# A change to a kernel

A Trainium2 kernel in raw Bass. Each change is traced through the code before it is run; then its result is given, and at the end why.

## The inputs

From the reference program:

~~~python
kernel_name = 'mk_decoder_preln_d2_seqx_r8_1fea44'
~~~

The reference program's inputs, by name, type and shape:

~~~text
x: float32 [4, 256, 256]
ctx_1024: float32 [4, 256, 128]
L0_attn_Wq: float32 [256, 256]
L0_attn_Wk: float32 [64, 256]
L0_attn_Wv: float32 [64, 256]
L0_attn_Wo: float32 [256, 256]
L0_xattn_in_proj_w: float32 [256, 128]
L0_xattn_conv_w: float32 [256, 1, 4]
L0_xattn_conv_b: float32 [256]
L0_xattn_x_proj_w: float32 [40, 256]
L0_xattn_dt_proj_w: float32 [256, 8]
L0_xattn_dt_proj_b: float32 [256]
L0_xattn_A_log: float32 [256, 16]
L0_xattn_D: float32 [256]
L0_ffn_gate_w: float32 [704, 256]
L0_ffn_up_w: float32 [704, 256]
L0_ffn_down_w: float32 [256, 704]
L0_ffn_gate_s: float32 [704]
L0_ffn_up_s: float32 [704]
L0_ffn_down_s: float32 [256]
L1_attn_w_qkv: float32 [3072, 256]
L1_attn_w_o: float32 [256, 2048]
L1_attn_qn_g: float32 [128]
L1_attn_qn_b: float32 [128]
L1_attn_kn_g: float32 [128]
L1_attn_kn_b: float32 [128]
L1_xattn_in_proj_w: float32 [256, 128]
L1_xattn_conv_w: float32 [256, 4]
L1_xattn_conv_b: float32 [256]
L1_xattn_x_proj_w: float32 [40, 256]
L1_xattn_dt_proj_w: float32 [256, 8]
L1_xattn_dt_proj_b: float32 [256]
L1_xattn_A_log: float32 [256, 16]
L1_xattn_D: float32 [256]
L1_ffn_Wr: float32 [32, 256]
L1_ffn_br: float32 [32]
L1_ffn_W1: float32 [32, 128, 256]
L1_ffn_W2: float32 [32, 256, 128]
L1_ffn_Ws1: float32 [256, 256]
L1_ffn_Ws2: float32 [256, 256]
~~~

## The kernel

This version passes the check below. Parts that the changes do not touch are left out, as marked.

~~~python
from contextlib import ExitStack
import concourse.bass as bass
import numpy as np
from concourse import mybir
F32 = mybir.dt.float32
BF16 = mybir.dt.bfloat16
F32R = mybir.dt.float32r
I32 = mybir.dt.int32
ALU = mybir.AluOpType
ACT = mybir.ActivationFunctionType
AX = mybir.AxisListType
P = 128
B, S, HID = 4, 256, 256
T = B * S
NT = T // P
HC = HID // P
DM, DI, DS, DC, DR = 128, 256, 16, 4, 8
DT = DI // P
# ... lines 19 to 21 left out
NQKV0 = NQK0 + KV0 * D0
# ... lines 23 to 33 left out
SB_LOADS = 4
# ... lines 35 to 38 left out
PK_CW = PK_IN + DI
PK_CB = PK_CW + DC * DI
PK_DB = PK_CB + DT
# ... lines 42 to 46 left out
LAYER_STEPS = 2 * DS
# ... lines 48 to 51 left out
class Chain:
    def __init__(self, eng, sem):
        self.eng, self.sem, self.n = eng, sem, 0
    def step(self, ins):
        self.n += 1
        ins.then_inc(self.sem, 1)
        return self.n
    def wait(self, mark=None):
        self.eng.wait_ge(self.sem, self.n if mark is None else mark)
    def link(self, ins):
        self.step(ins)
        self.wait()
def build(nc, io, out):
    ctx = ExitStack()
    with ctx:
        def sb(name, shape, dt=F32):
            return ctx.enter_context(nc.sbuf_tensor(name, shape, dt))
        def sem(name):
            return ctx.enter_context(nc.semaphore(name))
        X = sb("X", [P, NT, HID])
        H = sb("H", [P, NT, HID])
        hT = sb("hT", [P, HC, T])
        ctxp = sb("ctxp", [P, B, S + DC - 1])
        pkb = sb("pkb", [P, PK_N])
        pk = [pkb, pkb]
        skip = sb("skip", [P, 2, DT])
        dtw = [sb(f"dtw{l}", [DR, DI]) for l in range(2)]
        LW = [pk[l][:, PK_CW:PK_CW + DC * DI].rearrange("p (k n) -> p k n", k=DC) for l in range(2)]
        scan_base = nc.sbuf_base
        DEL = sb("DEL", [P, DT, T])
        DU = sb("DU", [P, DT, T])
        ACC = sb("ACC", [P, DT, T])
        U = ACC
        dA = [sb(f"dA{s}", [P, DT, T]) for s in range(2)]
        hS = [sb(f"hS{s}", [P, DT, T]) for s in range(2)]
        BCb = [sb(f"BCb{s}", [P, 2, HALF]) for s in range(SB_LOADS)]
        def ring(tiles, g):
            k = g % RING
# ... lines 90 to 95 stand in the diff
        MHh, MHl = split("MHh", 2, [P, 2, T]), split("MHl", 3, [P, 2, T])
        Wh, Wl = split("Wh", 4, [P, WRING, 512]), split("Wl", 5, [P, WRING, 512])
        negA = sb("negA", [P, DT * DS])
        cbh = sb("cbh", [P, DT])
        ident = sb("ident", [P, P])
# ... lines 101 to 114 left out
        WB = sb("WB", [P, HC, NQ1 + 2 * NK1])
# ... lines 116 to 124 left out
        def ar(k0, n):
            return arena[:, int(k0 * kb):int(k0 * kb) + n]
        Q0 = ar(0, NT * NQKV0).rearrange("p (t n) -> p t n", t=NT)
# ... lines 128 to 138 left out
        V0 = ar(20, NT * (2 * D0 + 1)).rearrange("p (t n) -> p t n", t=NT)
        rden0 = sb("rden0", [P, 4])
        O0 = tabs[0:D0 + 1, :, :, :].rearrange("p a b c -> p (a b c)")[:, 0:2 * S]
        aT0 = hT
        QK0, QKV0 = Q0[:, :, 0:NQK0], Q0.rearrange("p t (n d) -> p (t n) d", d=D0)
# ... lines 144 to 149 stand in the diff
        ft1 = [ar(28 + 2 * s, 512) for s in range(2)]
        rope1 = ar(32, 8 * D1).rearrange("p (i h d) -> p i h d", i=4, h=2)
        gains = ar(36, 8 * D1).rearrange("p (i d) -> p i d", i=8)
        SQ = ar(0, 1024).rearrange("p (t n) -> p t n", t=2)
# ... lines 154 to 187 left out
        rsum = router(2, NT)
# ... lines 189 to 201 stand in the diff
            job_tr_mm job_tr_copied v_mm v_copied s1_mm s1_max s1_exp s1_rc s1_norm pt1_mm pt1_copied pv1_mm at1_copied o1_mm
            r_bias r_mm r_exp r_tr r_sum r_gate gt_mm gt_copied gate_stored h_hi h_lo_dve h_lo_pool w_hi w_lo
            m_mm m_relu m_sq m_gated m_hid m_hi m_lo m_out m_last out_done""".split()
        s = {n: sem(n) for n in names}
# ... lines 206 to 213 left out
        CONV_BANK = [0, 4]
        ACC_BANK = 6
        FD_BANK = [4, 2]
        @block.sync
# ... lines 218 to 226 stand in the diff
            sp.dma_start(sin0, io["sin0"]).then_inc(ld["rope0"], 16)
            sp.dma_start(identb[:], io["identb"]).then_inc(ld["masks"], 16)
            sp.dma_start(mask0[:], io["mask0"]).then_inc(ld["masks"], 16)
# ... lines 230 to 236 stand in the diff
                sp.dma_start(BCb[g % SB_LOADS][:].rearrange("p r t -> p (r t)"), src).then_inc(ld_bc[g % SB_LOADS], 16)
# ... lines 238 to 252 stand in the diff
            sp.dma_start(rope1, io["rope1"]).then_inc(ld["rope1"], 16)
            sp.dma_start(gains, io["gains"]).then_inc(ld["rope1"], 16)
            sp.dma_start(WB[:], io["wqkv1"]).then_inc(ld["wqkv1"], 16)
            for g in range(LAYER_STEPS, STEPS):
# ... lines 257 to 259 left out
            for i in range(2):
                sp.dma_start(WS[i], io["we"][E + i]).then_inc(ld["shared"], 16)
            sp.dma_start(WRT, io["wrt"]).then_inc(ld["route"], 16)
            sp.dma_start(BR, io["br"]).then_inc(ld["route"], 16)
            for e in range(WRING):
                sp.dma_start(WE[e], io["we"][e]).then_inc(ld_we[e], 16)
# ... lines 266 to 268 left out
            with sp.Fori(1, E // WRING, 1) as i:
                for k in range(WRING):
                    sp.wait_ge(s["m_lo"], WRING * i + (k - WRING + 3))
                    sp.dma_start(WE[k], io["we"][bass.ds(WRING * i + k, 1)].rearrange("a p n -> (a p) n")).then_inc(ld_we[k], 16)
# ... lines 273 to 278 left out
        def _(pool):
            gp = nc.gpsimd
            ch = Chain(pool, s["pool_chain"])
            gp.memset(mhalf[:], -0.5).then_inc(s["init"], 1)
            floor = float(np.exp(np.float32(-SOFTCAP)))
            for i in range(2):
                gp.memset(PT0[i][:, :, 0, W0:S], floor).then_inc(s["pt0_fill"], 1)
                gp.memset(PT0[i][:, :, 1, 0:P], floor).then_inc(s["pt0_fill"], 1)
            pool.wait_ge(s["init"], 1)
            def ln_rstd(L):
                for hf in range(2):
                    z = slice(4 * hf, 4 * hf + 4)
                    pool.wait_ge(s["ln_mv"], NT * L + 4 * hf + 4)
# ... lines 292 to 305 stand in the diff
                for x in range(2):
                    pick = lambda a, y: tb0(a)[:, :, hf, :].rearrange("p b (n d) -> p b n d", d=D0)[:, :, :, 16 * y:16 * y + 16]
# ... lines 308 to 315 stand in the diff
            pool.wait_ge(s["rope0_mean"], 1)
            gp.tensor_tensor(QKV0, QKV0, heads0(st0[:, 0, :]), ALU.subtract).then_inc(s["rope0_rot"], 1)
# ... lines 318 to 329 left out
            for c in range(HC):
                w = WB[:, c, 0:NQ1 + NK1].rearrange("p (h d) -> p h d", d=D1)
                gp.tensor_tensor(w, w, wmean[:, c, :].unsqueeze(2).broadcast_to([P, H1 + KV1, D1]), ALU.add).then_inc(s["w1_centered"], 1)
# ... lines 333 to 344 left out
            def w_low(x, src):
                slot = x % WRING
                gp.tensor_tensor(Wl[:, slot, :], src, Wh[:, slot, :].bitcast(F32), ALU.subtract).then_inc(s["w_lo"], 1)
            def hid_low(p):
                gp.tensor_tensor(MHl[:, p, :], MH[p], MHh[:, p, :].bitcast(F32), ALU.subtract).then_inc(s["m_lo"], 1)
# ... lines 350 to 355 left out
            gp.tensor_tensor(hTl[:, :, z], hT[:, :, z], hTh[:, :, z].bitcast(F32), ALU.subtract).then_inc(s["h_lo_pool"], 1)
# ... lines 357 to 374 left out
        @block.scalar
# ... lines 376 to 409 stand in the diff
                act.wait_ge(s["nega_exp"], l + 1)
# ... lines 411 to 418 stand in the diff
                if g >= RING:
                    act.wait_ge(s["scan_done"], g - RING + 1)
                bands2 = lambda a: a.rearrange("p (b s) -> p b s", b=2)[:, :, 1:S]
                for d in tiles:
                    sc.activation(bands2(ring(dA, g)[:, d, :]), bands2(DEL[:, d, pair(pr)]), ACT.Exp,
                                  scale=negA[:, d * DS + n:d * DS + n + 1]).then_inc(s["da_ready"], 1)
            def y_copy(w):
                act.wait_ge(s["acc_mm"], PAIR_STEPS * (w + 1))
                sc.copy(ACC[:, :, pair(w % 2)], ps[:, ACC_BANK:ACC_BANK + 2, :]).then_inc(s["y_out"], 1)
            def ln_tr_copy(i, halves=(0, 1)):
                for hf in halves:
                    act.wait_ge(s["ln_tr_mm"], 4 * i + 2 * hf + 1)
                    sc.copy(hT[:, 0, 512 * hf:512 * hf + 512], ps[:, TR_BANK[i][hf], :]).then_inc(s["ln_tr_act"], 1)
# ... lines 432 to 444 stand in the diff
                    ssm_da(k)
                    if k == PAIR_STEPS + RING - 1:
# ... lines 447 to 456 stand in the diff
                sc.copy(K40[:, :, g, :].rearrange("p t (r d) -> p t r d", d=D0),
                        Q0[:, :, c:c + D0].unsqueeze(2).broadcast_to([P, NT, 4, D0])).then_inc(s["k4_ready"], 1)
            for g in range(KV0):
                c = NQK0 + D0 * g
                sc.copy(V0[:, :, (D0 + 1) * g:(D0 + 1) * g + D0], Q0[:, :, c:c + D0]).then_inc(s["v0_ready"], 1)
            for i in range(8):
# ... lines 463 to 468 stand in the diff
                sc.copy(aT0[:, 0, 512 * hf:512 * hf + 512], ps[:, 4, :]).then_inc(s["a_tr_act"], 1)
            def pv0_copy(u):
# ... lines 471 to 473 left out
                sc.copy(O0, ps[0:D0 + 1, 4, :]).then_inc(s["pv0_copied"], 1)
            for u in range(UNITS0):
# ... lines 476 to 479 left out
                sc.activation(TH0[u % 2], ps[:, sb0:sb0 + 2, 0:W0 + P], ACT.Tanh, scale=SCORE0).then_inc(s["s0_tanh"], 1)
# ... lines 481 to 485 left out
                sc.activation(pt[:, :, 0, 0:W0], TH0[u % 2][:, :, 0:W0], ACT.Exp, scale=SOFTCAP).then_inc(s["s0_exp"], 1)
                sc.activation(pt[:, :, 1, P:S], TH0[u % 2][:, :, W0:W0 + P], ACT.Exp, scale=SOFTCAP).then_inc(s["s0_exp"], 1)
# ... lines 488 to 495 left out
            def gate_tanh(l):
                for hf in range(2):
                    act.wait_ge(s["ln_h"], NT * (3 * l + 1) + 4 * hf + 4)
                    sc.activation(hT[:, hf, :], H[:, 4 * hf:4 * hf + 4, :].rearrange("p a b -> p (a b)"), ACT.Tanh,
                                  scale=0.5).then_inc(s["gate_tanh"], 1)
# ... lines 501 to 508 stand in the diff
                m = mlen(j // 2)
# ... lines 510 to 512 left out
                    act.wait_ge(s["f_hid"], 2 * (j - 1))
# ... lines 514 to 524 stand in the diff
                ssm_da(g)
            ln_tr_copy(2, (0,))
# ... lines 527 to 532 left out
            def job_copy(b, i, x):
# ... lines 534 to 540 left out
                sc.copy(dst[:, 2 * x:2 * x + 2, :].rearrange("p a b -> p (a b)"), ps[:, job_bank(j) + x, :]).then_inc(s["job_tr_copied"], 1)
            def v_copy(b):
# ... lines 543 to 546 left out
                sc.copy(V1[b % 2], ps[:, k:k + 2, :]).then_inc(s["v_copied"], 1)
# ... lines 548 to 556 left out
            def norm1(u):
                p = u % 2
                act.wait_ge(s["s1_rc"], u + 1)
                sc.mul(P1[p][:, 0:P], P1[p][:, 0:P], rc1[:, p, 0:1]).then_inc(s["s1_norm"], 1)
                sc.mul(P1[p][:, P:3 * P], P1[p][:, P:3 * P], rc1[:, p, 1:2]).then_inc(s["s1_norm"], 1)
# ... lines 562 to 605 left out
            for hf in range(2):
# ... lines 607 to 609 left out
                sc.copy(hTh[:, :, z], hT[:, :, z]).then_inc(s["h_hi"], 1)
            def relu(p):
                sc.activation(MR[p], ps[:, 2 * p:2 * p + 2, :].rearrange("p a b -> p (a b)"), ACT.Relu).then_inc(s["m_relu"], 1)
            def hid_high(p):
                sc.copy(MHh[:, p, :], MH[p]).then_inc(s["m_hi"], 1)
            act.wait_ge(ld["route"], 32)
            sc.mul(BR, BR, -1.0).then_inc(s["r_bias"], 1)
            act.wait_ge(s["r_mm"], 1)
            act.wait_ge(s["r_bias"], 1)
            sc.activation(rET, ps[0:E, 4:6, :].rearrange("p a b -> p (a b)"), ACT.Exp, scale=-1.0, bias=BR).then_inc(s["r_exp"], 1)
# ... lines 620 to 627 left out
            sc.copy(gT, ps[0:E, 2:4, :].rearrange("p a b -> p (a b)")).then_inc(s["gt_copied"], 1)
# ... lines 629 to 649 left out
        def _(dve):
# ... lines 651 to 700 stand in the diff
                v.tensor_tensor(ring(hS, g), DU[:, :, pair(pr)], b, ALU.mult).then_inc(s["dbu_ready"], 1)
            def ssm_scan(g):
                h, a = ring(hS, g), ring(dA, g)
                f = lambda z: z.rearrange("p d t -> p (d t)")
                dve.wait_ge(s["dbu_ready"], g + 1)
                dve.wait_ge(s["da_ready"], DT * (g + 1))
                v.tensor_tensor_scan(f(h), f(a), f(h), 0.0, ALU.mult, ALU.add).then_inc(s["scan_done"], 1)
                dve.wait_ge(s["scan_done"], g + 1)
                c = BCb[g % SB_LOADS][:, 1:2, :].broadcast_to([P, DT, HALF])
                v.tensor_tensor(h, h, c, ALU.mult).then_inc(s["c_ready"], 1)
            def ssm_step(g):
                ssm_dbu(g)
                ssm_scan(g)
            def ln_stats(L, hf):
                tiles = range(4 * hf, 4 * hf + 4)
# ... lines 716 to 724 left out
                for k, t in enumerate(tiles):
                    ch.wait(base + k + 1)
# ... lines 727 to 732 left out
            def ln_tr_copy(i, hf):
                dve.wait_ge(s["ln_tr_mm"], 4 * i + 2 * hf + 2)
                v.tensor_copy(hT[:, 1, 512 * hf:512 * hf + 512], ps[:, TR_BANK[i][hf] + 1, :]).then_inc(s["ln_tr_dve"], 1)
            def residual(bank0, ready, count, hf):
                dve.wait_ge(s[ready], count)
                x = X[:, 4 * hf:4 * hf + 4, :].rearrange("p t d -> p (t d)")
                v.tensor_tensor(x, x, ps[:, bank0 + 2 * hf:bank0 + 2 * hf + 2, :].rearrange("p a b -> p (a b)"),
                                ALU.add).then_inc(s["x_new"], 1)
            def fd_residual(hf):
# ... lines 742 to 744 left out
                v.tensor_tensor(x, x, ps[:, k:k + 2, :].rearrange("p a b -> p (a b)"), ALU.add).then_inc(s["x_new"], 1)
            both = (0, 1)
# ... lines 747 to 774 stand in the diff
            ch.link(v.tensor_single_scalar(st0[:, 2, :].bitcast(I32), st0[:, 1, :].bitcast(I32), 1, ALU.arith_shift_right))
            ch.link(v.tensor_scalar(st0[:, 2, :].bitcast(I32), st0[:, 2, :].bitcast(I32), -1.0, float(0x5F3759DF), ALU.mult, ALU.add))
            for k in range(4):
                ch.link(v.tensor_tensor(st0[:, 3, :], st0[:, 2, :], st0[:, 2, :], ALU.mult))
# ... lines 779 to 795 left out
                                ALU.mult).then_inc(s["at0_ready"], 1)
# ... lines 797 to 803 stand in the diff
                        at0(u)
# ... lines 805 to 817 left out
            def gate(l):
                for hf in both:
                    dve.wait_ge(s["gate_tanh"], 2 * l + hf + 1)
                    flat = H[:, 4 * hf:4 * hf + 4, :].rearrange("p a b -> p (a b)")
                    v.scalar_tensor_tensor(flat, hT[:, hf, :], 1.0, flat, ALU.add, ALU.mult).then_inc(s["gate_h"], 1)
                for hf in both:
                    dve.wait_ge(s["gate_mm"], 2 * l + hf + 1)
                    dve.wait_ge(s["y_out"], 2 * l + hf + 1)
                    two = lambda a: a.rearrange("p (k j) n -> p k (j n)", k=2)
# ... lines 827 to 830 left out
                    v.tensor_tensor(x, x, h, ALU.add).then_inc(s["x_new"], 1)
                    ln_stats(2 + 3 * l, hf)
            gate(0)
            for hf in both:
# ... lines 835 to 843 stand in the diff
            def w1_means():
                dve.wait_ge(ld["wqkv1"], 16)
                for c in range(HC):
                    ch.step(v.tensor_reduce(wmean[:, c, :], WB[:, c, 0:NQ1 + NK1].rearrange("p (h d) -> p h d", d=D1), AX.X, ALU.add))
                ch.wait()
                v.tensor_scalar(wmean[:], wmean[:], -1.0 / D1, None, ALU.mult).then_inc(s["w1_mean"], 1)
            def tables():
                dve.wait_ge(ld["rope1"], 32)
# ... lines 852 to 861 left out
                ch.wait()
            step = iter(range(LAYER_STEPS, LAYER_STEPS + SSM1_IN_FFN))
            for j in range(2 * NI):
# ... lines 865 to 867 left out
                v.scalar_tensor_tensor(ft1[j % 2][0:m, :], fth[j % 2][0:m, :], 1.0, ps[0:m, 2 * (j % 2), :], ALU.add,
                                       ALU.mult).then_inc(s["f_hid"], 1)
                dve.wait_ge(s["f_hid"], 2 * j + 1)
                v.scalar_tensor_tensor(hid0[0:m, i, 512 * hf:512 * hf + 512], ps[0:m, 2 * (j % 2) + 1, :], fsc[0:m, 1, i:i + 1],
# ... lines 872 to 886 stand in the diff
            ssm_step(next(step))
            fd_residual(0)
            ln_stats(3, 0)
            ssm_step(next(step))
# ... lines 891 to 912 left out
            def job_sum(b, i):
# ... lines 914 to 917 left out
                v.tensor_reduce(jst[:, j % 2, 0, :], job_s(j).rearrange("p t (h d) -> p (t h) d", d=D1), AX.X, ALU.add).then_inc(s["job_sum"], 1)
            def job_rope(b, i):
                j, x = JOB[b, i], 0 if i else 1
                dve.wait_ge(s["job_rot"], 3 * (j + 1))
                v.tensor_tensor(job_a(j), job_a(j), job_b(j), ALU.add).then_inc(s["job_add"], 1)
# ... lines 923 to 995 left out
            ch.wait()
# ... lines 997 to 999 left out
            ch.wait()
# ... lines 1001 to 1006 left out
            ch.wait()
# ... lines 1008 to 1010 left out
            ch.wait()
# ... lines 1012 to 1028 left out
            for hf in both:
                residual(4, "m_last", hf + 1, hf)
# ... lines 1031 to 1044 stand in the diff
                    for d in range(DT):
                        last = mm(ps[:, ACC_BANK + j // 2, 256 * (j % 2) + P * d:256 * (j % 2) + P * d + P], src[:, d, P * j:P * j + P], ident[:],
                                  start=(first and j % 2 == 0 and d == 0), stop=final, is_transpose=True, skip_group_check=True)
                return last
# ... lines 1049 to 1075 stand in the diff
                    pe.wait_ge(s["ln_h"], NT * L + 4 * hf + 4)
                    for c in range(HC):
                        for t in range(4):
                            last = tr(ps[:, TR_BANK[i][hf] + c, P * t:P * t + P], H[:, 4 * hf + t, P * c:P * c + P], ident[:])
                        last.then_inc(s["ln_tr_mm"], 1)
            def ln_ready(i, hf):
# ... lines 1082 to 1092 stand in the diff
                    pe.wait_ge(s["qkv0_copied"], t - 3)
                for c in range(HC):
                    last = mm(ps[:, 4 + t % 4, 0:NQKV0], hT[:, c, P * t:P * t + P], WQKV0[:, c, :], start=(c == 0), stop=(c == HC - 1))
# ... lines 1096 to 1102 stand in the diff
                g, part, hf = i // 4, (i // 2) % 2, i % 2
                if i >= 4:
# ... lines 1105 to 1114 left out
            pe.wait_ge(ld["masks"], 48)
# ... lines 1116 to 1148 left out
            def a_tr(hf):
                pe.wait_ge(s["at0_ready"], UNITS0 if hf else A_TR_UNIT + 1)
                for c in range(HC):
# ... lines 1152 to 1158 stand in the diff
                    if k >= n:
                        break
# ... lines 1161 to 1182 left out
            pe.wait_ge(s["s0_tanh"], UNITS0)
            o0(0)
# ... lines 1185 to 1191 stand in the diff
                    pe.wait_ge(s["gate_h"], 2 * l + hf + 1)
                    for j in range(4):
                        for d in range(DT):
                            c = 256 * (j % 2) + P * d
                            last = tr(ps[:, 2 * hf + j // 2, c:c + P], H[:, 4 * hf + 2 * (j // 2) + d, P * (j % 2):P * (j % 2) + P], ident[:])
# ... lines 1197 to 1203 stand in the diff
            for j in range(2 * NI):
# ... lines 1205 to 1208 left out
                for x in range(2):
                    for c in range(HC):
                        last = mm(ps[0:m, 2 * (j % 2) + x, :], WGU[:, c, INTER * x + P * i:INTER * x + P * i + m],
# ... lines 1212 to 1223 stand in the diff
                for t in range(4 * hf, 4 * hf + 4):
                    for i in range(NI):
                        m = mlen(i)
                        last = mm(ps[:, FD_BANK[hf] + (t % 4) // 2, 256 * (t % 2):256 * (t % 2) + 256], hid0[0:m, i, P * t:P * t + P], WDN[0:m, i, :],
# ... lines 1228 to 1411 left out
PREP_XDBL, PREP_DT = 1, 3
# ... lines 1413 to 1495 left out
    before = {}
    for one, two in zip(claims, claims[1:]):
        before[two] = one
# ... lines 1499 to 1502 left out
def _layout(i):
# ... lines 1504 to 1512 left out
    for l in range(2):
        q = lambda n: a[f"L{l}_xattn_{n}"]
        cw = q("conv_w").reshape(DI, DC)
        xp = q("x_proj_w")
# ... lines 1517 to 1528 left out
    sc = np.zeros((2, NI * P), f)
# ... lines 1530 to 1562 left out
def kernel(**inputs):
# ... lines 1564 to 1567 left out
    io = {n: nc.dram_tensor("in_" + n, z.shape, mybir.dt.from_np(z.dtype), kind="ExternalInput").ap() for n, z in arrays.items()}
# ... lines 1569 to 1572 left out
~~~

## The check

Each version is built for the chip and then run in the instruction-level simulator with its race detector on. The run must end, and the outputs must be finite and agree with the reference within bounds. A version can fail by a data race, a semaphore race, a deadlock, NaN or inf, wrong values, a read of memory that it has not written, or a refusal by the build. The simulator fills memory that was never written with NaN and refuses most reads of bytes that still belong to an earlier tile.

## Change 1, to the kernel above

~~~diff
--- before.py
+++ after.py
@@ -90,6 +90,7 @@
             flat = tiles[k // 2][:].rearrange("p d t -> p (d t)")
             return flat[:, DT * HALF * (k % 2):DT * HALF * (k % 2) + DT * HALF].rearrange("p (d t) -> p d t", d=DT)
         pair = lambda pr: slice(HALF * pr, HALF * pr + HALF)
+        prep = lambda k: (k // 2, k % 2)
         def split(name, place, shape):
             return nc.alloc_sbuf_tensor_at(name, shape, F32R, offset=scan_base + place * DT * T * 4)
         hTh, hTl = split("hTh", 0, [P, HC, T]), split("hTl", 1, [P, HC, T])
@@ -144,6 +145,12 @@
         nh0 = NT * NQKV0 // D0
         heads0 = lambda a: a.unsqueeze(2).broadcast_to([P, nh0, D0])
         tb0 = lambda a: a.rearrange("p (b h) n -> p b h n", h=2)
+        def temps(k):
+            if k == 1:
+                two = lambda a: a.rearrange("p (d t) -> p d t", d=DT)
+                return (two(ar(38, 1024)), two(ar(42, 1024)), two(WB[:, 0, 2048:3072]), ar(46, 512)[0:DR + 2 * DS, :])
+            i = k % 2
+            return (ring(hS, 2 * i), ring(hS, 2 * i + 1), ring(dA, 2 + i), ring(dA, i)[0:DR + 2 * DS, 0, :])
         WDN = ar(40, NI * HID).rearrange("p (i n) -> p i n", i=NI)
         hid0 = ar(0, NI * T).rearrange("p (i t) -> p i t", i=NI)
         fth = [ar(24 + 2 * s, 512) for s in range(2)]
@@ -189,13 +196,13 @@
         ps = ctx.enter_context(nc.psum_tensor("ps", [P, 8, 512], F32))
         bc_dram = nc.dram_tensor("bc_dram", [2, 2, DS, 2, HALF], F32, kind="Internal").ap()
         gate_dram = nc.dram_tensor("gate_dram", [E, T], F32, kind="Internal").ap()
-        ld = {n: sem("ld_" + n) for n in ("ctx", "pk0", "pk1", "x", "ident", "masks", "rope0", "rope1", "wqkv0",
+        ld = {n: sem("ld_" + n) for n in ("ctx", "pk0", "pk1", "dtw0", "skip", "x", "ident", "masks", "rope0", "rope1", "wqkv0",
                                           "wo0", "ffn", "wdn", "wqkv1", "wo1", "shared", "route")}
         ld_bc = [sem(f"ld_bc{s}") for s in range(SB_LOADS)]
         ld_we = [sem(f"ld_we{s}") for s in range(WRING)]
         ld_gb = [sem(f"ld_gb{s}") for s in range(WRING)]
-        names = """act_chain dve_chain pool_chain init lw_ready conv_mm conv_tanh u_ready xdbl_mm xdbl_copied bc_stored
-            dtpre_mm sp_abs sp_exp sp_ln delta_ready du_ready skip_ready da_cols_zero da_ready dbu_ready scan_done c_ready acc_mm y_out
+        names = """act_chain dve_chain pool_chain init lw_ready conv_mm conv_tanh u_half u_ready xdbl_mm xdbl_copied bc_stored
+            dtpre_mm sp_abs sp_max sp_exp sp_one sp_ln delta_ready du_ready skip_ready da_cols_zero da_ready dbu_ready scan_done c_ready acc_mm y_out
             ln_mv ln_rstd ln_h ln_tr_mm ln_tr_act ln_tr_dve qkv0_mm qkv0_copied rope0_cos rope0_sin rope0_add rope0_mean rope0_rot rope0_sq rope0_rs rope0_done v0_ready k4_ready tr0_mm tr0_copied
             s0_mm s0_tanh s0_exp pv0_mm pv0_copied pv0_tr at0_den at0_ready a_tr_mm a_tr_act a_tr_dve o0_mm x_new fsc_ready gate_tanh gate_h gate_mm gate_t nega_exp nega_ready pt0_fill
             f_mm f_tanh f_hid fd_mm wdn_ready w1_mean w1_centered tabs_ready job_mm job_sq job_rot job_sum job_rstd job_add job_rope
@@ -218,9 +225,9 @@
         def _(sp):
             sp.dma_start(ctxp[:], io["ctxp"]).then_inc(ld["ctx"], 16)
             sp.dma_start(pk[0][:], io["pk0"]).then_inc(ld["pk0"], 16)
-            sp.dma_start(dtw[0][:], io["dtw0"]).then_inc(ld["pk0"], 16)
-            sp.dma_start(skip[:], io["skip"]).then_inc(ld["pk0"], 16)
             sp.dma_start(X[:], xr).then_inc(ld["x"], 16)
+            sp.dma_start(dtw[0][:], io["dtw0"]).then_inc(ld["dtw0"], 16)
+            sp.dma_start(skip[:], io["skip"]).then_inc(ld["skip"], 16)
             sp.dma_start(ident[:], io["ident"]).then_inc(ld["ident"], 16)
             sp.dma_start(WQKV0, io["wqkv0"]).then_inc(ld["wqkv0"], 16)
             sp.dma_start(cos0, io["cos0"]).then_inc(ld["rope0"], 16)
@@ -230,7 +237,7 @@
             sp.dma_start(mask1[:], io["mask1"]).then_inc(ld["masks"], 16)
             def load_bc(g):
                 l, pr, n = place(g)
-                sp.wait_ge(s["bc_stored"], 16 * (l + 1))
+                sp.wait_ge(s["bc_stored"], 16 * (2 * l + pr + 1))
                 if g >= SB_LOADS:
                     sp.wait_ge(s["c_ready"], g - SB_LOADS + 1)
                 src = bc_dram[l, pr, n].rearrange("r t -> (r t)").partition_broadcast(P)
@@ -238,15 +245,17 @@
             sp.dma_start(WO0, io["wo0"]).then_inc(ld["wo0"], 16)
             for g in range(SB_LOADS):
                 load_bc(g)
-            sp.wait_ge(s["delta_ready"], 1)
-            sp.wait_ge(s["sp_exp"], 1)
+            for g in range(SB_LOADS, 8):
+                load_bc(g)
+            sp.wait_ge(s["delta_ready"], 2)
+            sp.wait_ge(s["sp_exp"], 2)
             sp.wait_ge(s["nega_exp"], 1)
             sp.dma_start(pk[1][:], io["pk1"]).then_inc(ld["pk1"], 16)
             sp.dma_start(dtw[1][:], io["dtw1"]).then_inc(ld["pk1"], 16)
             sp.dma_start(WA[:, 0:HC * 2 * INTER], io["ffn"]).then_inc(ld["ffn"], 16)
             sp.dma_start(fsc[:, 0:2, :], io["fsc"]).then_inc(ld["ffn"], 16)
             sp.dma_start(dsc[:], io["dsc"]).then_inc(ld["ffn"], 16)
-            for g in range(SB_LOADS, LAYER_STEPS):
+            for g in range(8, LAYER_STEPS):
                 load_bc(g)
             sp.wait_ge(s["o0_mm"], 2)
             sp.dma_start(WDN, io["wdn"]).then_inc(ld["wdn"], 16)
@@ -292,14 +301,16 @@
                     ch.link(gp.tensor_scalar(lnve[:, z], lnmv[:, z, 1], 1e-5, None, ALU.add))
                     gp.tensor_tensor(lnrs[:, z], lnve[:, z], mhalf[:, z], ALU.pow).then_inc(s["ln_rstd"], 1)
             def zero_cols(l, slot):
+                k = 3 if l else 0
                 if slot == 0:
-                    pool.wait_ge(s["bc_stored"], 16 * (l + 1))
-                    pool.wait_ge(s["dtpre_mm"], DT * (l + 1))
+                    pool.wait_ge(s["bc_stored"], 16 * (k + 1))
+                    pool.wait_ge(s["dtpre_mm"], k + 1)
                 else:
-                    pool.wait_ge(s["delta_ready"], l + 1)
+                    pool.wait_ge(s["delta_ready"], k + 1)
                 gp.memset(dA[slot][:].rearrange("p d (b s) -> p (d b) s", b=B)[:, :, 0:1], 0.0).then_inc(s["da_cols_zero"], 1)
             ln_rstd(0)
             zero_cols(0, 0)
+            zero_cols(0, 1)
             pool.wait_ge(s["qkv0_copied"], NT)
             pool.wait_ge(ld["rope0"], 32)
             for hf in range(2):
@@ -308,8 +319,6 @@
                     sn = sin0[:, hf, :].rearrange("p (n d) -> p n d", d=D0)[:, :, 16 * x:16 * x + 16]
                     gp.tensor_tensor(pick(RB, x), pick(QK0, 1 - x), sn.unsqueeze(1).broadcast_to([P, B, H0 + KV0, 16]),
                                      ALU.mult).then_inc(s["rope0_sin"], 1)
-                    if hf == 0 and x == 1:
-                        zero_cols(0, 1)
             pool.wait_ge(s["rope0_sin"], 4)
             pool.wait_ge(s["rope0_cos"], 1)
             gp.tensor_tensor(QK0, RA, RB, ALU.add).then_inc(s["rope0_add"], 1)
@@ -376,34 +385,56 @@
         def _(act):
             sc = nc.scalar
             ch = Chain(act, s["act_chain"])
-            def conv_tanh(l, d):
-                act.wait_ge(s["conv_mm"], DT * l + d + 1)
+            def conv_tanh(k, d):
+                l, pr = prep(k)
+                act.wait_ge(s["conv_mm"], DT * k + d + 1)
                 act.wait_ge(s["lw_ready"], l + 1)
-                c0 = CONV_BANK[l] + 2 * d
                 if l:
                     act.wait_ge(s["da_ready"], DT * LAYER_STEPS)
-                sc.activation(DEL[:, d, :], ps[:, c0:c0 + 2, :].rearrange("p a b -> p (a b)"), ACT.Tanh,
+                sc.activation(DEL[:, d, pair(pr)], ps[:, CONV_BANK[l] + 2 * pr + d, :], ACT.Tanh,
                               bias=cbh[:, d:d + 1], scale=0.5).then_inc(s["conv_tanh"], 1)
-            def xdbl_copy(l):
-                act.wait_ge(s["xdbl_mm"], l + 1)
-                c0 = CONV_BANK[l]
-                sc.copy(dA[0][0:DR + 2 * DS, 0, :], ps[0:DR + 2 * DS, c0:c0 + 2, :].rearrange("p a b -> p (a b)")).then_inc(s["xdbl_copied"], 1)
-                act.wait_ge(s["xdbl_copied"], l + 1)
-                act.dma_start(bc_dram[l].rearrange("h n r t -> (n r) h t"),
-                              dA[0][DR:DR + 2 * DS, 0, :].rearrange("p (h t) -> p h t", h=2)).then_inc(s["bc_stored"], 16)
-            def softplus(l):
+            def u_half(k, d):
+                l, pr = prep(k)
+                if l:
+                    act.wait_ge(s["dbu_ready"], LAYER_STEPS)
+                sc.activation(DU[:, d, pair(pr)], ps[:, CONV_BANK[l] + 2 * pr + d, :], ACT.Identity,
+                              bias=cbh[:, d:d + 1], scale=0.5).then_inc(s["u_half"], 1)
+            def xdbl_copy(k):
+                l, pr = prep(k)
+                x = temps(k)[3]
+                act.wait_ge(s["xdbl_mm"], k + 1)
+                sc.copy(x, ps[0:DR + 2 * DS, CONV_BANK[l] + 2 * pr, :]).then_inc(s["xdbl_copied"], 1)
+                act.wait_ge(s["xdbl_copied"], k + 1)
+                act.dma_start(bc_dram[l, pr].rearrange("n r t -> (n r) t"), x[DR:DR + 2 * DS, :]).then_inc(s["bc_stored"], 16)
+            def softplus(k):
+                l, pr = prep(k)
+                e, one = temps(k)[0:2]
+                act.wait_ge(s["dtpre_mm"], k + 1)
                 for d in range(DT):
-                    act.wait_ge(s["dtpre_mm"], DT * l + d + 1)
-                    c0 = CONV_BANK[l] + 2 * d
-                    sc.activation(hS[0][:, d, :], ps[:, c0:c0 + 2, :].rearrange("p a b -> p (a b)"), ACT.Abs,
+                    sc.activation(e[:, d, :], ps[:, CONV_BANK[l] + 2 * pr + d, :], ACT.Abs,
                                   bias=pk[l][:, PK_DB + d:PK_DB + d + 1]).then_inc(s["sp_abs"], 1)
-                act.wait_ge(s["sp_abs"], DT * (l + 1))
-                sc.activation(hS[0][:], hS[0][:], ACT.Exp, scale=-1.0).then_inc(s["sp_exp"], 1)
-            def softplus_ln(l):
-                act.wait_ge(s["sp_exp"], l + 1)
-                sc.activation(dA[1][:], hS[0][:], ACT.Ln, bias=1.0).then_inc(s["sp_ln"], 1)
+                act.wait_ge(s["sp_abs"], DT * (k + 1))
+                sc.activation(e, e, ACT.Exp, scale=-1.0).then_inc(s["sp_exp"], 1)
+                if k == 0:
+                    return
+                for d in range(DT):
+                    sc.activation(DEL[:, d, pair(pr)], ps[:, CONV_BANK[l] + 2 * pr + d, :], ACT.Relu,
+                                  bias=pk[l][:, PK_DB + d:PK_DB + d + 1]).then_inc(s["sp_max"], 1)
+                act.wait_ge(s["sp_exp"], k + 1)
+                sc.activation(one, e, ACT.Identity, bias=1.0).then_inc(s["sp_one"], 1)
+            def softplus_ln(k):
+                e, ln = temps(k)[0], temps(k)[2]
+                act.wait_ge(s["sp_exp"], k + 1)
+                sc.activation(ln, e, ACT.Ln, bias=1.0).then_inc(s["sp_ln"], 1)
+            def d_u(k):
+                l, pr = prep(k)
+                act.wait_ge(ld["skip"], 16)
+                act.wait_ge(s["du_ready"], k + 1)
+                for d in range(DT):
+                    last = sc.mul(ACC[:, d, pair(pr)], U[:, d, pair(pr)], skip[:, l, d:d + 1])
+                last.then_inc(s["skip_ready"], 1)
             def neg_a(l):
-                act.wait_ge(ld[f"pk{l}"], 48 - 16 * l)
+                act.wait_ge(ld[f"pk{l}"], 16 + 16 * l)
                 if l:
                     act.wait_ge(s["da_ready"], DT * LAYER_STEPS)
                 sc.activation(negA[:], pk[l][:, PK_A:PK_A + DT * DS], ACT.Exp).then_inc(s["nega_exp"], 1)
@@ -411,8 +442,8 @@
                 sc.mul(negA[:], negA[:], -1.0).then_inc(s["nega_ready"], 1)
             def ssm_da(g, tiles=range(DT)):
                 l, pr, n = place(g)
-                if g % LAYER_STEPS == 0:
-                    act.wait_ge(s["delta_ready"], l + 1)
+                if n == 0:
+                    act.wait_ge(s["delta_ready"], 2 * l + pr + 1)
                     act.wait_ge(s["nega_ready"], l + 1)
                 if g % LAYER_STEPS < RING:
                     act.wait_ge(s["da_cols_zero"], 2 * l + (g % RING) // 2 + 1)
@@ -432,13 +463,14 @@
             neg_a(0)
             for d in range(DT):
                 conv_tanh(0, d)
-            ln_tr_copy(0)
+            conv_tanh(1, 0)
             xdbl_copy(0)
             softplus(0)
             softplus_ln(0)
-            for t in range(NT):
-                act.wait_ge(s["qkv0_mm"], t + 1)
-                sc.copy(Q0[:, t, :], ps[:, 4 + t % 4, 0:NQKV0]).then_inc(s["qkv0_copied"], 1)
+            conv_tanh(1, 1)
+            for d in range(DT):
+                u_half(1, d)
+            ln_tr_copy(0)
             step = iter(range(LAYER_STEPS))
             def steps_to(n):
                 for k in step:
@@ -447,10 +479,22 @@
                         y_copy(0)
                     if k >= n:
                         break
+            steps_to(0)
+            d_u(0)
+            xdbl_copy(1)
+            steps_to(1)
+            softplus(1)
+            softplus_ln(1)
             steps_to(2)
+            for t in range(NT):
+                act.wait_ge(s["qkv0_mm"], t + 1)
+                sc.copy(Q0[:, t, :], ps[:, 4 + t % 4, 0:NQKV0]).then_inc(s["qkv0_copied"], 1)
+            steps_to(4)
+            d_u(1)
+            steps_to(6)
             act.wait_ge(s["rope0_rot"], 1)
             sc.activation(SQ0, Q0.rearrange("p t n -> p (t n)"), ACT.Square).then_inc(s["rope0_sq"], 1)
-            steps_to(5)
+            steps_to(9)
             act.wait_ge(s["rope0_done"], 1)
             for g in range(KV0):
                 c = H0 * D0 + D0 * g
@@ -463,6 +507,9 @@
                 act.wait_ge(s["tr0_mm"], i + 1)
                 g, part, hf = i // 4, (i // 2) % 2, i % 2
                 dst = (qT0, kT0)[part][:, g, 512 * hf:512 * hf + 512]
+                if i == 0:
+                    act.wait_ge(s["bc_stored"], 32)
+                    act.wait_ge(s["delta_ready"], 2)
                 sc.copy(dst, ps[:, 2 + i % 4, :]).then_inc(s["tr0_copied"], 1)
             def a_tr_copy(hf):
                 act.wait_ge(s["a_tr_mm"], 2 * hf + 1)
@@ -501,8 +548,11 @@
             gate_tanh(0)
             y_copy(1)
             neg_a(1)
-            for d in range(DT):
-                conv_tanh(1, d)
+            for k in (2, 3):
+                for d in range(DT):
+                    conv_tanh(k, d)
+                for d in range(DT):
+                    u_half(k, d)
             ln_tr_copy(1)
             step = iter(range(LAYER_STEPS, LAYER_STEPS + SSM1_IN_FFN))
             for j in range(2 * NI):
@@ -514,11 +564,18 @@
                 sc.activation(fth[j % 2][0:m, :], ps[0:m, 2 * (j % 2), :], ACT.Tanh,
                               scale=fsc[0:m, 2, j // 2:j // 2 + 1]).then_inc(s["f_tanh"], 1)
                 if j == PREP_XDBL:
-                    xdbl_copy(1)
+                    xdbl_copy(2)
+                    xdbl_copy(3)
                 if j == PREP_DT:
-                    softplus(1)
+                    softplus(2)
                 if j == PREP_DT + 1:
-                    softplus_ln(1)
+                    softplus(3)
+                if j == PREP_DT + 2:
+                    softplus_ln(2)
+                    softplus_ln(3)
+                if j == PREP_DT + 5:
+                    d_u(2)
+                    d_u(3)
                 if j in FFN_SSM_AT:
                     ssm_da(next(step))
             for g in step:
@@ -651,50 +708,58 @@
             v = nc.vector
             ch = Chain(dve, s["dve_chain"])
             def lw(l):
-                dve.wait_ge(ld[f"pk{l}"], 48 - 16 * l)
+                dve.wait_ge(ld[f"pk{l}"], 16 + 16 * l)
                 if l:
-                    dve.wait_ge(s["conv_tanh"], DT)
+                    dve.wait_ge(s["conv_tanh"], 2 * DT)
+                    dve.wait_ge(s["u_half"], DT)
                 ch.step(v.tensor_scalar(cbh[:], pk[l][:, PK_CB:PK_CB + DT], 0.5, None, ALU.mult))
                 w = pk[l][:, PK_IN:PK_IN + DI].unsqueeze(1).broadcast_to([P, DC, DI])
                 ch.wait()
                 v.tensor_tensor(LW[l], LW[l], w, ALU.mult).then_inc(s["lw_ready"], 1)
-            def u_half(l, d):
-                dve.wait_ge(s["conv_tanh"], DT * l + d + 1)
-                c0 = CONV_BANK[l] + 2 * d
-                return ch.step(v.tensor_scalar(DU[:, d, :], ps[:, c0:c0 + 2, :].rearrange("p a b -> p (a b)"),
-                                               pk[l][:, PK_CB + d:PK_CB + d + 1], 0.5, ALU.add, ALU.mult))
-            def u_calc(l, d, mark):
-                ch.wait(mark)
-                v.scalar_tensor_tensor(U[:, d, :], DEL[:, d, :], 1.0, DU[:, d, :], ALU.add, ALU.mult).then_inc(s["u_ready"], 1)
-            def delta_max(l):
+            def u_half0(d):
+                dve.wait_ge(s["conv_tanh"], d + 1)
+                return ch.step(v.tensor_scalar(DU[:, d, pair(0)], ps[:, CONV_BANK[0] + d, :], pk[0][:, PK_CB + d:PK_CB + d + 1], 0.5,
+                                               ALU.add, ALU.mult))
+            def u_calc(k, d, mark=None):
+                l, pr = prep(k)
+                if k == 0:
+                    ch.wait(mark)
+                else:
+                    dve.wait_ge(s["conv_tanh"], DT * k + d + 1)
+                    dve.wait_ge(s["u_half"], DT * (k - 1) + d + 1)
+                v.scalar_tensor_tensor(U[:, d, pair(pr)], DEL[:, d, pair(pr)], 1.0, DU[:, d, pair(pr)], ALU.add,
+                                       ALU.mult).then_inc(s["u_ready"], 1)
+            def delta_max0():
                 for d in range(DT):
-                    dve.wait_ge(s["sp_abs"], DT * l + d + 1)
-                    c0 = CONV_BANK[l] + 2 * d
-                    ch.step(v.tensor_scalar(DEL[:, d, :], ps[:, c0:c0 + 2, :].rearrange("p a b -> p (a b)"),
-                                            pk[l][:, PK_DB + d:PK_DB + d + 1], 0.0, ALU.add, ALU.max))
-            def delta_round(l):
-                dve.wait_ge(s["sp_exp"], l + 1)
-                ch.link(v.tensor_scalar(hS[1][:], hS[0][:], 1.0, None, ALU.add))
-                ch.link(v.scalar_tensor_tensor(hS[1][:].rearrange("p a b -> p (a b)"), hS[1][:].rearrange("p a b -> p (a b)"), -1.0,
-                                               hS[0][:].rearrange("p a b -> p (a b)"), ALU.add, ALU.subtract))
-                ch.step(v.tensor_tensor(DEL[:], DEL[:], hS[1][:], ALU.subtract))
-            def delta_sum(l):
+                    dve.wait_ge(s["sp_abs"], d + 1)
+                    ch.step(v.tensor_scalar(DEL[:, d, pair(0)], ps[:, CONV_BANK[0] + d, :], pk[0][:, PK_DB + d:PK_DB + d + 1], 0.0,
+                                            ALU.add, ALU.max))
+            def delta_round(k):
+                pr = k % 2
+                e, one = temps(k)[0:2]
+                dve.wait_ge(s["sp_exp"], k + 1)
+                if k == 0:
+                    ch.link(v.tensor_scalar(one, e, 1.0, None, ALU.add))
+                else:
+                    dve.wait_ge(s["sp_one"], k)
+                    dve.wait_ge(s["sp_max"], DT * k)
+                flat = lambda a: a.rearrange("p a b -> p (a b)")
+                ch.link(v.scalar_tensor_tensor(flat(one), flat(one), -1.0, flat(e), ALU.add, ALU.subtract))
+                ch.step(v.tensor_tensor(DEL[:, :, pair(pr)], DEL[:, :, pair(pr)], one, ALU.subtract))
+            def delta_sum(k):
+                pr = k % 2
                 ch.wait()
-                dve.wait_ge(s["sp_ln"], l + 1)
-                v.tensor_tensor(DEL[:], DEL[:], dA[1][:], ALU.add).then_inc(s["delta_ready"], 1)
-            def delta_u(l):
-                dve.wait_ge(s["delta_ready"], l + 1)
-                v.tensor_tensor(DU[:], DEL[:], U[:], ALU.mult).then_inc(s["du_ready"], 1)
-            def d_u(l):
-                dve.wait_ge(s["du_ready"], l + 1)
-                for d in range(DT):
-                    last = v.tensor_scalar(ACC[:, d, :], U[:, d, :], skip[:, l, d:d + 1], None, ALU.mult)
-                last.then_inc(s["skip_ready"], 1)
+                dve.wait_ge(s["sp_ln"], k + 1)
+                v.tensor_tensor(DEL[:, :, pair(pr)], DEL[:, :, pair(pr)], temps(k)[2], ALU.add).then_inc(s["delta_ready"], 1)
+            def delta_u(k):
+                pr = k % 2
+                dve.wait_ge(s["delta_ready"], k + 1)
+                v.tensor_tensor(DU[:, :, pair(pr)], DEL[:, :, pair(pr)], U[:, :, pair(pr)], ALU.mult).then_inc(s["du_ready"], 1)
             def ssm_dbu(g):
                 l, pr, n = place(g)
                 dve.wait_ge(ld_bc[g % SB_LOADS], 16 * (g // SB_LOADS + 1))
-                if g % LAYER_STEPS == 0:
-                    dve.wait_ge(s["du_ready"], l + 1)
+                if n == 0:
+                    dve.wait_ge(s["du_ready"], 2 * l + pr + 1)
                 if g >= RING:
                     dve.wait_ge(s["acc_mm"], g - RING + 1)
                 b = BCb[g % SB_LOADS][:, 0:1, :].broadcast_to([P, DT, HALF])
@@ -747,28 +812,35 @@
             lw(0)
             for hf in both:
                 ln_stats(0, hf)
+            for d in range(DT):
+                u_calc(0, d, u_half0(d))
             for hf in both:
                 ln_apply(0, hf)
-            for d in range(DT):
-                u_calc(0, d, u_half(0, d))
-            for hf in both:
-                ln_tr_copy(0, hf)
-            delta_max(0)
+            delta_max0()
             delta_round(0)
             delta_sum(0)
             delta_u(0)
             ssm_dbu(0)
-            d_u(0)
+            for hf in both:
+                ln_tr_copy(0, hf)
+            for d in range(DT):
+                u_calc(1, d)
+            ssm_scan(0)
+            ssm_step(1)
+            ssm_step(2)
+            delta_round(1)
+            delta_sum(1)
+            delta_u(1)
             dve.wait_ge(s["qkv0_copied"], NT)
             dve.wait_ge(ld["rope0"], 32)
             v.tensor_tensor(tb0(RA), tb0(QK0), cos0.unsqueeze(1).broadcast_to([P, B, 2, NQK0]), ALU.mult).then_inc(s["rope0_cos"], 1)
-            ssm_scan(0)
-            ssm_step(1)
+            for g in range(3, 6):
+                ssm_step(g)
             dve.wait_ge(s["rope0_add"], 1)
             ch.link(v.tensor_reduce(st0[:, 0, :], QKV0, AX.X, ALU.add))
             v.tensor_scalar(st0[:, 0, :], st0[:, 0, :], 1.0 / D0, None, ALU.mult).then_inc(s["rope0_mean"], 1)
-            ssm_step(2)
-            ssm_step(3)
+            ssm_step(6)
+            ssm_step(7)
             dve.wait_ge(s["rope0_sq"], 1)
             ch.link(v.tensor_reduce(st0[:, 1, :], SQ0.rearrange("p (n d) -> p n d", d=D0), AX.X, ALU.add))
             ch.link(v.tensor_scalar(st0[:, 1, :], st0[:, 1, :], 1.0 / D0, 1e-6, ALU.mult, ALU.add))
@@ -797,7 +869,7 @@
             def a_tr_copy(hf):
                 dve.wait_ge(s["a_tr_mm"], 2 * hf + 2)
                 v.tensor_copy(aT0[:, 1, 512 * hf:512 * hf + 512], ps[:, 5, :]).then_inc(s["a_tr_dve"], 1)
-            for g in range(4, LAYER_STEPS - 4):
+            for g in range(8, LAYER_STEPS - 4):
                 ssm_step(g)
                 for u in range(UNITS0):
                     if AT0_AT[u] == g:
@@ -835,9 +907,9 @@
                 ln_apply(2, hf)
             for hf in both:
                 ln_tr_copy(1, hf)
-            marks = [u_half(1, d) for d in range(DT)]
-            for d in range(DT):
-                u_calc(1, d, marks[d])
+            for k in (2, 3):
+                for d in range(DT):
+                    u_calc(k, d)
             dve.wait_ge(ld["ffn"], 48)
             ch.link(v.tensor_scalar(fsc[:, 2, :], fsc[:, 0, :], 0.5, None, ALU.mult))
             v.tensor_tensor(fsc[:, 1, :], fsc[:, 1, :], fsc[:, 2, :], ALU.mult).then_inc(s["fsc_ready"], 1)
@@ -872,15 +944,16 @@
                                        ft1[j % 2][0:m, :], ALU.mult, ALU.mult).then_inc(s["f_hid"], 1)
                 if j == 1:
                     w1_means()
-                if j == PREP_DT:
-                    delta_max(1)
                 if j == PREP_DT + 1:
-                    delta_round(1)
+                    delta_round(2)
                 if j == PREP_DT + 2:
-                    delta_sum(1)
+                    delta_round(3)
                 if j == PREP_DT + 3:
-                    delta_u(1)
-                    d_u(1)
+                    delta_sum(2)
+                    delta_u(2)
+                if j == PREP_DT + 4:
+                    delta_sum(3)
+                    delta_u(3)
                 if j in FFN_SSM_AT:
                     ssm_step(next(step))
             ssm_step(next(step))
@@ -1031,14 +1104,14 @@
         @block.tensor
         def _(pe):
             mm, tr = nc.tensor.matmul, nc.tensor.transpose
-            def conv(l, tiles=range(DT)):
+            def conv(k, tiles=range(DT)):
+                l, pr = prep(k)
                 pe.wait_ge(s["lw_ready"], l + 1)
                 pe.wait_ge(ld["ctx"], 16)
                 for d in tiles:
-                    for hf in range(2):
-                        for k in range(DC):
-                            last = mm(ps[:, CONV_BANK[l] + 2 * d + hf, :], LW[l][:, k, P * d:P * d + P], ctxp[:, 2 * hf:2 * hf + 2, k:k + S],
-                                      start=(k == 0), stop=(k == DC - 1))
+                    for c in range(DC):
+                        last = mm(ps[:, CONV_BANK[l] + 2 * pr + d, :], LW[l][:, c, P * d:P * d + P], ctxp[:, 2 * pr:2 * pr + 2, c:c + S],
+                                  start=(c == 0), stop=(c == DC - 1))
                     last.then_inc(s["conv_mm"], 1)
             def add_tr(src, first, final):
                 for j in range(4):
@@ -1049,27 +1122,29 @@
             def acc(g):
                 l, pr, n = place(g)
                 if n == 0:
-                    pe.wait_ge(s["skip_ready"], l + 1)
+                    pe.wait_ge(s["skip_ready"], 2 * l + pr + 1)
+                    if l:
+                        pe.wait_ge(s["delta_ready"], 4)
                     if g:
                         pe.wait_ge(s["y_out"], g // PAIR_STEPS)
                     add_tr(ACC[:, :, pair(pr)], True, False)
                 pe.wait_ge(s["c_ready"], g + 1)
                 add_tr(ring(hS, g), False, n == DS - 1).then_inc(s["acc_mm"], 1)
-            def xdbl(l):
-                pe.wait_ge(s["u_ready"], DT * (l + 1))
+            def xdbl(k):
+                l, pr = prep(k)
+                pe.wait_ge(s["u_ready"], DT * (k + 1))
                 xp = pk[l][:, PK_X:PK_N].rearrange("p (d n) -> p d n", d=DT)
-                for hf in range(2):
-                    for d in range(DT):
-                        last = mm(ps[0:DR + 2 * DS, CONV_BANK[l] + hf, :], xp[:, d, :], U[:, d, 512 * hf:512 * hf + 512],
-                                  start=(d == 0), stop=(d == DT - 1))
+                for d in range(DT):
+                    last = mm(ps[0:DR + 2 * DS, CONV_BANK[l] + 2 * pr, :], xp[:, d, :], U[:, d, pair(pr)], start=(d == 0), stop=(d == DT - 1))
                 last.then_inc(s["xdbl_mm"], 1)
-            def dtpre(l):
-                pe.wait_ge(s["xdbl_copied"], l + 1)
+            def dtpre(k):
+                l, pr = prep(k)
+                pe.wait_ge(s["xdbl_copied"], k + 1)
+                if k == 0:
+                    pe.wait_ge(ld["dtw0"], 16)
                 for d in range(DT):
-                    for hf in range(2):
-                        last = mm(ps[:, CONV_BANK[l] + 2 * d + hf, :], dtw[l][:, P * d:P * d + P], dA[0][0:DR, 0, 512 * hf:512 * hf + 512],
-                                  start=True, stop=True)
-                    last.then_inc(s["dtpre_mm"], 1)
+                    last = mm(ps[:, CONV_BANK[l] + 2 * pr + d, :], dtw[l][:, P * d:P * d + P], temps(k)[3][0:DR, :], start=True, stop=True)
+                last.then_inc(s["dtpre_mm"], 1)
             def ln_tr(i, halves=(0, 1)):
                 L = TR_LNS[i]
                 for hf in halves:
@@ -1082,11 +1157,15 @@
                 pe.wait_ge(s["ln_tr_act"], 2 * i + hf + 1)
                 pe.wait_ge(s["ln_tr_dve"], 2 * i + hf + 1)
             conv(0)
+            conv(1, (0,))
+            xdbl(0)
+            dtpre(0)
+            conv(1, (1,))
             pe.wait_ge(ld["ident"], 16)
             ln_tr(0)
-            xdbl(0)
+            xdbl(1)
+            dtpre(1)
             pe.wait_ge(ld["wqkv0"], 16)
-            dtpre(0)
             for t in range(NT):
                 ln_ready(0, 1)
                 if t >= 4:
@@ -1096,7 +1175,7 @@
                 last.then_inc(s["qkv0_mm"], 1)
             pe.wait_ge(s["delta_ready"], 1)
             pe.wait_ge(s["qkv0_copied"], NT)
-            for g in range(4):
+            for g in range(8):
                 acc(g)
             pe.wait_ge(s["rope0_done"], 1)
             for i in range(8):
@@ -1152,7 +1231,7 @@
                     for t in range(4):
                         last = tr(ps[:, 4 + c, P * t:P * t + P], H[:, 4 * hf + t, P * c:P * c + P], ident[:])
                     last.then_inc(s["a_tr_mm"], 1)
-            step = iter(range(4, LAYER_STEPS))
+            step = iter(range(8, LAYER_STEPS))
             def acc_to(n):
                 for k in step:
                     acc(k)
@@ -1185,7 +1264,7 @@
             acc_to(LAYER_STEPS - 5)
             a_tr(1)
             o0(1)
-            conv(1, (0,))
+            conv(2)
             acc_to(LAYER_STEPS - 1)
             def gate_tr(l):
                 for hf in range(2):
@@ -1197,7 +1276,7 @@
                     last.then_inc(s["gate_mm"], 1)
             gate_tr(0)
             pe.wait_ge(s["y_out"], 2)
-            conv(1, (1,))
+            conv(3)
             ln_tr(1)
             step = iter(range(LAYER_STEPS, LAYER_STEPS + SSM1_IN_FFN))
             pe.wait_ge(ld["ffn"], 48)
@@ -1212,12 +1291,14 @@
                                   hT[:, c, 512 * hf:512 * hf + 512], start=(c == 0), stop=(c == HC - 1))
                 last.then_inc(s["f_mm"], 1)
                 if j == PREP_XDBL:
-                    xdbl(1)
+                    xdbl(2)
+                    xdbl(3)
                 if j == PREP_DT:
-                    dtpre(1)
+                    dtpre(2)
+                    dtpre(3)
                 if j - 2 in FFN_SSM_AT:
                     acc(next(step))
-            pe.wait_ge(s["delta_ready"], 2)
+            pe.wait_ge(s["delta_ready"], 4)
             pe.wait_ge(s["f_hid"], 4 * NI)
             pe.wait_ge(s["wdn_ready"], NI)
             def fd(hf):
~~~

### Trace

1. Hunks in order.
- `prep(k)` gives (layer, half).
- `temps(k)`: k=1 uses arena offsets 38, 42, 46 and WB columns 2048:3072; other k use ring slots of hS and dA.
- Semaphores: `dtw0` and `skip` split from `pk0`; `u_half`, `sp_max`, `sp_one` added.
- SP: loads reordered; `load_bc` waits `bc_stored` at 16*(2l+pr+1); eight loads precede pk1.
- Pool: `zero_cols` uses k=0 or k=3; slot 1 is zeroed earlier.
- ScalarE: half-wise `conv_tanh`, `xdbl_copy`, `softplus`; new `u_half` and `d_u`; new step schedule; qT0 copies wait on `bc_stored` 32 and `delta_ready` 2.
- ScalarE FFN: `xdbl_copy(2)` then `xdbl_copy(3)`.
- VectorE: half-wise u and delta; `d_u` removed; eight early steps.
- TensorE: half-wise conv, xdbl, dtpre; eight early accs; `delta_ready` 4 before layer 1 accs.

2. Load semaphores. `pk0` now has one DMA, and the waits use 16 + 16*l: 16 for l=0, and 32 for l=1, where pk1 and dtw1 both increment. `dtpre(0)` waits `ld["dtw0"]` 16 and `d_u` waits `ld["skip"]` 16. Every wait is on a semaphore's total, so these close.

3. Layer 0 PSUM. CONV_BANK[0]=0, bank = 2*pr+d: k=0 has banks 0,1 and k=1 has 2,3. `xdbl(0)` overwrites bank 0 after `u_ready` 2. Each u_calc follows a link on `u_half0`, which follows `conv_tanh`, so both readers are finished. `dtpre(0)` overwrites bank 0 after `xdbl_copied` 1. `delta_max0` reads bank d after `sp_abs` d+1, when ScalarE has finished with that bank. For k≥1 the Abs and Relu both sit on ScalarE. No two engines share a bank unordered here.

4. Layer 0 temporaries. k=0: e = hS ring 0, one = ring 1, ln = dA ring 2, x = dA ring 0. `zero_cols(0,0)` waits `bc_stored` 16 and `dtpre_mm` 1, covering both readers of x. `zero_cols(0,1)` waits `delta_ready` 1, covering ln. Step 0's `ssm_dbu` overwrites e after `delta_u(0)`, which waited `delta_ready` 1. For k=1, the arena temporaries are held until the qT0 copies wait `bc_stored` 32 and `delta_ready` 2. Some other aliases of offsets 38 to 48, and WB's width, are in left-out lines.

5. Does early layer 0 deadlock? ScalarE: da 0, `d_u(0)`, `xdbl_copy(1)`, da 1, softplus(1), ln, da 2, eight qkv copies, da 3 and 4, `d_u(1)`, da 5 and 6. VectorE: steps 0 to 2, delta 1, the wait for qkv copies, steps 3 to 5, the mean, steps 6 and 7. Step 2 needs da 2, which does not wait for delta 1. da 6 needs `scan_done` 3. `rope0_rot` needs the mean, after step 5, whose da is already issued. Step 7 needs da 7, issued after SQ0, which needs only that mean. da 9 needs `scan_done` 6, which is step 5. SP's load 7 needs `c_ready` 4, step 3, whose own load was issued earlier. No cycle.

6. pk1 overwrites pkb. SP waits `delta_ready` 2, `sp_exp` 2, `nega_exp` 1. `delta_ready` 2 follows `sp_max` 2 and `sp_ln` 2, hence dtpre(1), xdbl(1) and conv(1). The PK_DB bias readers and xp readers are done. `lw(1)` also waits `u_half` 2 before rewriting cbh. Closed.

7. `bc_stored` in layer 0: can DMA 1 help meet a wait for 16? ScalarE issues `steps_to(0)` before `xdbl_copy(1)`. `ssm_da(0)` waits `da_cols_zero` 1, which Pool gives only after `pool.wait_ge(s["bc_stored"], 16)`. DMA 0 has therefore landed before DMA 1 is issued. The value 16 has one source, and 32 is a total at that time. Closed by that wait.

8. `bc_stored` in layer 1. The code is:
`if j == PREP_XDBL: xdbl_copy(2); xdbl_copy(3)` (two lines).
Each ends in `act.dma_start(bc_dram[l, pr]...).then_inc(s["bc_stored"], 16)`. Between the two issues ScalarE waits only `xdbl_mm` 4 and `xdbl_copied` 4. The first comes from TensorE after `u_ready` 8, all emitted before any reaction to the store; the second comes from ScalarE's own copy. Neither follows DMA 2's completion. Both stores are in flight from 32, going to 64.
SP's `load_bc(32)` has l=1, pr=0 and waits 16*(2+0+1) = 48. Is 48 reached by DMA 2 alone? No: DMA 3's increments, or a mix, can also bring it from 32 to 48. The Trainium skill's DMA page says that completion on one issuing engine is not FIFO and that two in-flight DMAs sharing a semaphore can satisfy a wait before the first has landed. So SP can read `bc_dram[1, 0]` while DMA 2 still writes it.

9. Could another wait on SP close this? `load_bc(32)` also waits `c_ready` 29, which belongs to layer 0. The printed SP waits before it concern `o0_mm` and layer 0. Lines 257 to 259 are left out and unchanged by the diff. `zero_cols(1,0)` waits 64, a total, but Pool signals ScalarE, not SP, and `ssm_da(32)` comes after both stores. The wait for 48 stays open.

10. Remaining layer 1. k=2 uses banks 4,5; k=3 uses 6,7 after `y_out` 2. `acc(32)` waits `delta_ready` 4, so banks 6,7 have been read. At j=PREP_DT+5=8 ScalarE does `d_u(2)`. VectorE's `delta_u(2)` is at j=6, as the old one was, so the first step finds `du_ready` 3. TensorE's acc follows its f_mm of the same trip, so ScalarE reaches `d_u`. The k=3 temporaries in hS rings 2,3 are finished by j=7, before step 34. No cycle appears.

11. Weighing. The layer 0 flow closes on its waits. The fault is the wait for 48 on `bc_stored`, reachable by increments of two unordered stores. It is structural, independent of the timing of a particular run, and a semaphore check should name it before the DRAM race that follows from it. The forecast is a semaphore race at `load_bc(32)`; the remaining doubt is whether the simulator takes stores of one queue as ordered.

Verdict before the run: it fails with a semaphore race (chance of passing: 27 in 100).

### Result

The version failed with a semaphore race.

~~~text
SemaphoreRace: SP (I-177) waits for semaphore $141 bc_stored >= 48, which can be met by Activation (I-1012) (incremented it to 48) and also by Activation (I-1016) (incremented it to 64): on hardware the wait may pass after either.
~~~

## Trying a fix

Step 8 found this fault: I-1012 and I-1016 are the stores of `xdbl_copy(2)` and `xdbl_copy(3)`, and 48 is layer 1's wait for half 0. A repair must count both stores, or separate them. Waiting for 64 on SP leaves ScalarE without a wait between them.

~~~diff
--- before.py
+++ after.py
@@ -238,5 +238,5 @@
             def load_bc(g):
                 l, pr, n = place(g)
-                sp.wait_ge(s["bc_stored"], 16 * (2 * l + pr + 1))
+                sp.wait_ge(s["bc_stored"], 64 if l else 16 * (pr + 1))
                 if g >= SB_LOADS:
                     sp.wait_ge(s["c_ready"], g - SB_LOADS + 1)
~~~

Four stores add 16 each, so 64 is the total and every layer 1 load follows both of its stores. Layer 0 keeps 16 and 32, separated by the waits of steps 6 and 7. Store 3 needs only conv, u and xdbl work that no layer 1 load feeds, so no cycle arises. The remaining risk is a fault hidden behind this message, most likely in the arena or `WB` aliases, which rest on left-out lines. Chance of passing: 84 in 100.

The patched version passed the check.

The pass bears out that 64 on SP closes the race; the patched version was not run on a chip. The patch cures the fault. It gives up the overlap of layer 1's half 0 loads with the half 1 store; with SP's old wait kept, an `act.wait_ge` for 48 before the second store would also order the two stores (not run). The forecast's "waits of steps 6 and 7" is wrong for 32: `act.wait_ge(s["bc_stored"], 32)` before the first qT0 copy separates it from layer 1's stores.

## Why change 1 failed

The deciding rule stands on the Trainium skill's DMA page: completion is not FIFO per issuing engine, so a count that two DMAs in flight can fill does not show that the first has landed. On a chip SP could load `bc_dram[1, 0]` while it is still being written, giving stale B and C rows (not run). Before the change each layer had one store, and the wait was `16 * (l + 1)`.

The trace in hindsight. Step 8 decided it. Step 7 rightly cleared the wait for 16 in layer 0, where Pool's wait gates `da_cols_zero` and so the second store. Recounted, 48, 64, `c_ready` 29 and `xdbl_mm` 4 hold. The result settles step 11's doubt: the checker does not take the increments of these two stores of one queue as ordered. Steps 4 and 9 touched left-out lines (arena aliases, WB's width, SP's lines 257 to 259); the pass of the patched version, which leaves these lines and placements alone, raises no objection to them in the simulator.

To carry over. When one DMA per phase is split into two on the same semaphore, check each wait for an intermediate total: unless the second issue follows that wait or the first's completion, wait for the total of both or give each in-flight store its own semaphore.
